# A change to a kernel

A Trainium2 kernel in Tile. Each change is traced through the code before it is run; then its result is given, and at the end why.

## The inputs

From the reference program:

~~~python
kernel_name = 'mk_seq_preln_d1_jaxref_r4_762ed8'
~~~

The reference program's inputs, by name, type and shape:

~~~text
L0_attn_x: float32 [8, 512, 256]
L0_attn_fWin: float32 [256, 1160]
L0_attn_fconvw: float32 [4, 1, 640]
L0_attn_fconvb: float32 [640]
L0_attn_fdtb: float32 [8]
L0_attn_fAlog: float32 [8]
L0_attn_fD: float32 [8]
L0_attn_fnormw: float32 [512]
L0_attn_fWout: float32 [512, 256]
L0_attn_bWin: float32 [256, 1160]
L0_attn_bconvw: float32 [4, 1, 640]
L0_attn_bconvb: float32 [640]
L0_attn_bdtb: float32 [8]
L0_attn_bAlog: float32 [8]
L0_attn_bD: float32 [8]
L0_attn_bnormw: float32 [512]
L0_attn_bWout: float32 [512, 256]
L0_attn_Wo: float32 [512, 256]
L0_attn_bo: float32 [256]
L0_ffn_W: float32 [256, 256]
L0_ffn_b: float32 [256]
L0_ffn_V_r: float32 [256, 32]
L0_ffn_C: float32 [256, 32]
~~~

## The kernel

This version passes the check below. Parts that the changes do not touch are left out, as marked.

~~~python
from contextlib import ExitStack
import concourse.bass as bass
import concourse.tile as tile
from concourse import mybir
from concourse.masks import make_identity
from concourse._compat import with_exitstack
F32 = mybir.dt.float32
AF = mybir.ActivationFunctionType
ALU = mybir.AluOpType
PSUM = bass.MemoryType.PSUM
DRAM = bass.MemoryType.DRAM
P = 128
NB, L, DM = 8, 512, 256
NC = L // P
DI = 512
NS = 64
NH, HD = 8, 64
NK = DM // P
NBLK = DI // P
DPROJ = 2 * DI + 2 * NS + NH
XBC0, DT0 = DI, 2 * DI + 2 * NS
NSG = 2
R = 32
EPS = 1e-5
# ... lines 25 to 42 left out
):
# ... lines 44 to 46 left out
    def pin():
        for i in traced[pinned["upto"]:]:
            if i.engine in pinned:
                tc.add_manual_dep(
                    i, pinned[i.engine].name,
                    mybir.DependencyInfo(mybir.DependencyClass.NoSync, mybir.DependencyReason.DATA),
                    reason="order",
                )
            pinned[i.engine] = i
        pinned["upto"] = len(traced)
    pe, dve, act, pool, sp = nc.tensor, nc.vector, nc.scalar, nc.gpsimd, nc.sync
    const = ctx.enter_context(tc.tile_pool(name="const", bufs=1))
    dram = ctx.enter_context(tc.tile_pool(name="dram", bufs=2, space=DRAM))
    p_seed = ctx.enter_context(tc.tile_pool(name="p_seed", bufs=1, space=PSUM))
    p_proj = ctx.enter_context(tc.tile_pool(name="p_proj", bufs=3, space=PSUM))
    p_tr = ctx.enter_context(tc.tile_pool(name="p_tr", bufs=2, space=PSUM))
    p_y = ctx.enter_context(tc.tile_pool(name="p_y", bufs=2, space=PSUM))
    xin = ctx.enter_context(tc.tile_pool(name="xin", bufs=2))
    seqp = ctx.enter_context(tc.tile_pool(name="seq", bufs=2))
    small = ctx.enter_context(tc.tile_pool(name="small", bufs=2))
    convp = ctx.enter_context(tc.tile_pool(name="conv", bufs=2))
    chp = ctx.enter_context(tc.tile_pool(name="chunk", bufs=2))
    outp = ctx.enter_context(tc.tile_pool(name="outp", bufs=2))
    def ps(p, shape, name):
        return p.tile(shape, F32, name=name, tag=p.name)
    xt = {}
    def load(b, chunks=1):
        xt[b] = xin.tile([P, NC, DM], F32, name=f"x_{b}", tag="x")
        for c in range(0, NC, NC // chunks):
            cs = slice(c, c + NC // chunks)
            sp.dma_start(out=xt[b][:, cs], in_=x[b].rearrange("(c p) d -> p c d", p=P)[:, cs])
    win_sb = const.tile([P, 2, NK, DT0], F32, name="win_sb")
    wdt = const.tile([P, NK, 2, 56], F32, name="wdt")
    conv_sb = const.tile([P, 2, NBLK + 1, 5], F32, name="conv_sb")
    normw_sb = const.tile([P, 2, NBLK], F32, name="normw_sb")
    bo_sb = const.tile([P, DM], F32, name="bo_sb")
    bf_sb = const.tile([P, DM], F32, name="bf_sb")
    dcol = const.tile([P, 2, NBLK], F32, name="dcol")
    dtb_col = const.tile([P, 1], F32, name="dtb_col")
    a_col = const.tile([P, 1], F32, name="a_col")
    def load_win(d, cols):
        sp.dma_start(out=win_sb[:, d, :, cols], in_=win[d].rearrange("(k p) n -> p k n", p=P)[:, :, cols])
    load(0, NC)
    for d in range(2):
        act.dma_start(out=conv_sb[:, d], in_=conv[d].rearrange("(k p) j -> p k j", p=P))
    load_win(0, slice(XBC0, DT0))
    load(1)
    load_win(1, slice(XBC0, DT0))
    pool.memset(wdt, 0.0)
    for d in range(2):
# ... lines 97 to 100 left out
        rows = slice(d * 64, (d + 1) * 64)
# ... lines 102 to 105 left out
    wd2 = const.tile([P, NK, 32], F32, name="wd2")
# ... lines 107 to 115 left out
        for two in range(2):
# ... lines 117 to 120 left out
    ident = const.tile([P, P], F32, name="ident")
    make_identity(nc, ident)
    seed = p_seed.tile([P, NC * P], F32, name="seed")
    zeros = const.tile([P, 1], F32, name="zeros")
    pool.memset(zeros, 0.0)
    neghalf = const.tile([P, NC], F32, name="neghalf")
    pool.memset(neghalf, -0.5)
    eps_col = const.tile([P, 1], F32, name="eps_col")
    pool.memset(eps_col, EPS / P)
    upto = const.tile([P, P + 1], F32, name="upto")
    pool.memset(upto, 1.0)
    onward = const.tile([P, P + 1], F32, name="onward")
    pool.memset(onward, 1.0)
    samed = const.tile([P, P], F32, name="samed")
# ... lines 135 to 137 left out
    fold = const.tile([P, 64], F32, name="fold")
    pool.tensor_tensor(fold, ident[:, :64], ident[:, 64:], ALU.add)
    wy = const.tile([P, 2, NBLK, DM], F32, name="wy")
    wf = const.tile([P, NK, DM], F32, name="wf")
    staged = {}
    def load_weights():
        for d in range(2):
            wot = chp.tile([P, NK, DI], F32, name=f"wot{d}", tag="lam", bufs=6)
            sp.dma_start(out=wot, in_=wout_t[d].rearrange("(k p) n -> p k n", p=P))
            wo_sb = chp.tile([P, NK, DM], F32, name=f"wo_sb{d}", tag="yg", bufs=12)
            sp.dma_start(out=wo_sb, in_=wo[d * DM:(d + 1) * DM].rearrange("(k p) n -> p k n", p=P))
            staged[d] = wot, wo_sb
        wt_sb = chp.tile([P, NK, DM], F32, name="wt_sb", tag="yg", bufs=12)
        sp.dma_start(out=wt_sb, in_=w_t.rearrange("(k p) n -> p k n", p=P))
        vt_sb = outp.tile([R, DM], F32, name="vt_sb", tag="xh2")
        sp.dma_start(out=vt_sb, in_=v_t)
        ct_sb = outp.tile([R, DM], F32, name="ct_sb", tag="xh2")
# ... lines 155 to 157 left out
        sp.dma_start(out=bf_sb, in_=b_ffn.to_broadcast([P, DM]))
    def prepare_wy(d, blks, aside=False):
        wot, wo_sb = staged[d]
        pw = ps(p_y, [P, 2, DM], f"pwy_{d}_{blks[0]}")
        for j, blk in enumerate(blks):
            for k in range(NK):
                pe.matmul(
                    pw[:, j, :], lhsT=wot[:, k, blk * P:(blk + 1) * P], rhs=wo_sb[:, k, :],
                    start=(k == 0), stop=(k == NK - 1),
                )
        for j, blk in enumerate(blks):
            to, scale = wy[:, d, blk, :], normw_sb[:, d, blk:blk + 1]
            if aside:
                act.activation(to, pw[:, j, :], AF.Copy, scale=scale)
            else:
                dve.tensor_scalar(to, pw[:, j, :], scale, None, ALU.mult)
    def prepare_wf():
        wt_sb, vt_sb, ct_sb = staged["ffn"]
        for k in range(NK):
            pw = ps(p_y, [P, DM], f"pwf_{k}")
            pe.matmul(pw, lhsT=vt_sb[:, k * P:(k + 1) * P], rhs=ct_sb, start=True, stop=True)
            dve.tensor_tensor(wf[:, k, :], pw, wt_sb[:, k, :], ALU.add)
    def statistics(src, n, name, only=None, mv=None):
        if mv is None:
            mv = small.tile([P, n, 2], F32, name=f"{name}_mv", tag=f"mv{n}")
        for c in range(n) if only is None else only:
            st = small.tile([P, 6], F32, name=f"{name}_st{c}", tag="st", bufs=4)
            dve.bn_stats(st, src[:, c, :])
            dve.bn_aggr(mv[:, c, :], st)
        return mv
    def inverse(mv, n, name):
        rs = small.tile([P, n], F32, name=f"{name}_rs", tag=f"lnrs{n}")
        pool.tensor_scalar(rs, mv[:, :, 1], 1.0, EPS, ALU.mult, ALU.add)
        pool.tensor_tensor(rs, rs, neghalf[:, :n], ALU.pow)
        return rs
    def scales(mv, n, name):
        rs = inverse(mv, n, name)
        nm = small.tile([P, n], F32, name=f"{name}_nm", tag=f"lnnm{n}")
        pool.tensor_tensor(nm, mv[:, :, 0], rs, ALU.mult)
        pool.tensor_scalar(nm, nm, -1.0, None, ALU.mult)
        return rs, nm
    seq = {b: {} for b in range(NB)}
    def stats1(b, c0):
        seq[b]["mv"] = statistics(xt[b], NC, f"ln1_{b}", range(c0, c0 + 2), seq[b].get("mv"))
    def scales1(b):
        seq[b]["rsnm"] = scales(seq[b].pop("mv"), NC, f"ln1_{b}")
    def norm1(b):
        rs, nm = seq[b].pop("rsnm")
        for c in range(NC):
            act.activation(
                xt[b][:, c, :], xt[b][:, c, :], AF.Identity, bias=nm[:, c:c + 1], scale=rs[:, c:c + 1]
            )
    def turn1(b, k):
        if k == 0:
            seq[b]["xhT"] = seqp.tile([P, NK, L], F32, name=f"xhT_{b}", tag="xhT", bufs=3)
        pt = ps(p_tr, [P, L], f"pxh_{b}_{k}")
        for c in range(NC):
            pe.transpose(pt[:, c * P:(c + 1) * P], xt[b][:, c, k * P:(k + 1) * P], ident)
        act.copy(seq[b]["xhT"][:, k, :], pt)
        if k == NK - 1:
            xt.pop(b)
    def sm(name, b0, shape=(P, P), bufs=1):
        return small.tile(list(shape), F32, name=f"{name}_{b0}", tag=name, bufs=bufs)
    F, W = slice(0, 64), slice(64, P)
    def softplus_v(b0, of):
        v, e = sm("v", b0) if b0 == 0 else of, sm("e", b0)
        act.activation(v, of, AF.Identity, bias=dtb_col[:, 0:1])
        act.activation(e, v, AF.Abs)
        act.activation(e, e, AF.Exp, scale=-1.0)
        return v, e
    def steps_raw(b0):
        half = L // 2
# ... lines 230 to 238 left out
        raw = convp.tile([P, half], F32, name=f"raw_{b0}", tag="raw", bufs=1)
        act.copy(raw, pd)
        rows = sm("v", b0)
        for d in range(2):
            for n, (i, j) in enumerate(quarters):
                for c in range(NC // 2):
                    r, o = d * 64 + ((j * (NC // 2) + c) * NSG + i) * NH, 32 * n + d * NH
                    sp.dma_start(out=rows[r:r + NH, :], in_=raw[o:o + NH, c * P:(c + 1) * P])
        return rows
    def steps_direct(pd, b0, i):
        for c in range(NC // 2):
            o = 24 - (c * NSG + i) * NH
            for k in range(NK):
                for n in range(4):
                    d, j = divmod(n, 2)
                    at = (j * (NC // 2) + c) * P
                    pe.matmul(
                        pd[32 * n:32 * (n + 1), :], lhsT=wdt[:, k, d, o:o + 32],
                        rhs=seq[b0 + i]["xhT"][:, k, at:at + P],
                        start=(i == 0 and c == 0 and k == 0), stop=(i == NSG - 1 and c == NC // 2 - 1 and k == NK - 1),
                        skip_group_check=True, tile_position=(0, 32 * n),
                    )
    class Steps:
        def __init__(self, b0, v, e):
            self.b0, self.v, self.e = b0, v, e
            self.r, self.dt = (sm(k, b0) for k in ("r", "dt"))
        def ratio(m):
            pzu = ps(p_proj if m.b0 else p_tr, [P, 2, P], f"pzu_{m.b0}")
            m.z, m.u = pzu[:, 0, :], pzu[:, 1, :]
            dve.tensor_scalar(m.z, m.e, 2.0, None, ALU.add)
            dve.reciprocal(m.r, m.z)
            dve.tensor_tensor(m.e, m.e, m.r, ALU.mult)
            dve.tensor_tensor(m.u, m.e, m.e, ALU.mult)
        def series(m):
            pol, u = m.r, m.u
            dve.tensor_scalar(pol, u, 1.0 / (2 * LOG1P_TERMS - 1), None, ALU.mult)
            for j in range(LOG1P_TERMS - 2, 0, -1):
                dve.scalar_tensor_tensor(pol, pol, 1.0 / (2 * j + 1), u, ALU.add, ALU.mult)
            dve.scalar_tensor_tensor(m.z, pol, 1.0, m.e, ALU.add, ALU.mult)
            dve.tensor_scalar(m.dt, m.v, 0.0, None, ALU.max)
            dve.scalar_tensor_tensor(m.dt, m.z, 2.0, m.dt, ALU.mult, ALU.add)
            dve.tensor_scalar(m.r, m.dt, a_col[:, 0:1], -1e30, ALU.mult, ALU.max)
        def exponential(m):
            m.da = m.v
            act.activation(m.da, m.r, AF.Exp)
        def decays(m):
            da = m.da
            dve.tensor_tensor_scan(upto[:, 1:], da, zeros.to_broadcast([P, P]), 1.0, ALU.mult, ALU.add)
            dve.tensor_tensor_scan(onward[:, P - 1::-1], da[:, ::-1], zeros.to_broadcast([P, P]), 1.0, ALU.mult, ALU.add)
            dve.memset(da[F, 0:1], 0.0)
            dve.memset(da[W, P - 1:P], 0.0)
            g = {}
            g["dat"] = dram.tile([P, P], F32, name=f"dat_{m.b0}", tag="dat")
            g["dec"] = dram.tile([P, P], F32, name=f"dec_{m.b0}", tag="dec")
# ... lines 293 to 297 left out
        def weigh(m):
            wl = m.e
            pool.tensor_tensor(wl[F], onward[F, 1:], m.dt[F], ALU.mult)
            pool.tensor_tensor(wl[W], upto[W, :P], m.dt[W], ALU.mult)
            seq[m.b0]["g"]["rows"] = m.dt, wl
    def steps_last(b0):
        g = seq[b0]["g"]
        last = g["last"] = sm("last", b0, (P, 64))
        act.activation(last[F], fold[F], AF.Copy, scale=upto[F, P:])
        act.activation(last[W], fold[W], AF.Copy, scale=onward[W, 0:1])
    def steps_by_token(b0):
        g = seq[b0]["g"]
        dt, wl = g.pop("rows")
        pt = ps(p_tr, [P, 2, P], f"pdw_{b0}")
        pe.transpose(pt[:, 0, :], dt, ident)
        pe.transpose(pt[:, 1, :], wl, ident)
        g["dw"] = sm("dw", b0, (P, 2, P), bufs=2)
        act.copy(g["dw"], pt)
    def steps_total(b0):
        g = seq[b0]["g"]
        pt = ps(p_tr, [P, NC, NSG * NH], f"ptot_{b0}")
        pe.matmul(pt.rearrange("p c j -> p (c j)"), lhsT=samed, rhs=g.pop("last"), start=True, stop=True)
        g["tot"] = sm("tot", b0, (P, NC, NSG * NH), bufs=2)
        act.copy(g["tot"][F], pt[F])
        act.copy(g["tot"][W], pt[W, ::-1, :])
    class Block:
        def __init__(self, b, d, blk):
            self.b, self.d, self.blk, self.s = b, d, blk, seq[b]
        def project(self, pool_of=None):
            b, d, blk, s = self.b, self.d, self.blk, self.s
            if ("xc", d) not in s and blk < NBLK:
                s["xc", d] = seqp.tile([P, NBLK, L], F32, name=f"xc_{b}_{d}", tag="xc", bufs=4)
            c0 = XBC0 + blk * P
            pp = self.pp = ps(pool_of or p_proj, [P, L], f"pp_{b}_{d}_{blk}")
            for k in range(NK):
                pe.matmul(
                    pp, lhsT=win_sb[:, d, k, c0:c0 + P], rhs=s["xhT"][:, k, :],
                    start=(k == 0), stop=(k == NK - 1),
                )
            if blk == NBLK:
                self.acc = convp.tile([P, L], F32, name=f"acc_{b}_{d}", tag="acc")
            else:
                self.acc = s["xc", d][:, blk, :]
            self.w = conv_sb[:, d, blk, :]
        def tap(self):
            act.activation(self.acc, self.pp, AF.Identity, bias=self.w[:, 4:5], scale=self.w[:, 3:4])
        def convolve(self):
            for j in range(1, 4):
                to, of = slice(j, L), slice(0, L - j)
                if self.d:
                    to, of = of, to
                dve.scalar_tensor_tensor(
                    self.acc[:, to], self.pp[:, of], self.w[:, 3 - j:4 - j], self.acc[:, to],
                    ALU.mult, ALU.add,
                )
        def convolve_aside(self):
            for j in range(1, 4):
                to, of = slice(j, L), slice(0, L - j)
                if self.d:
                    to, of = of, to
                tmp = chp.tile([P, L], F32, name=f"tmp_{self.b}_{self.d}_{self.blk}_{j}", tag="yg", bufs=12)
                act.activation(tmp[:, to], self.pp[:, of], AF.Copy, scale=self.w[:, 3 - j:4 - j])
                pool.tensor_tensor(self.acc[:, to], self.acc[:, to], tmp[:, to], ALU.add)
        def silu(self):
            b, d, s = self.b, self.d, self.s
            if self.blk < NBLK:
                act.activation(self.acc, self.acc, AF.Silu)
                return
            if "bb" not in s:
                s["bb"] = seqp.tile([P, NC, P], F32, name=f"bb_{b}", tag="bb")
                s["cc"] = seqp.tile([P, NC, P], F32, name=f"cc_{b}", tag="cc")
            bs, cs = slice(0, NS), slice(NS, P)
            for to, rows in ((s["bb"], bs), (s["cc"], cs)):
                half = to[d * NS:(d + 1) * NS]
                act.activation(
                    half if d == 0 else half[:, ::-1, :],
                    self.acc[rows, :].rearrange("p (c t) -> p c t", c=NC), AF.Silu,
                )
    def tokenwise_b(b, pool_of=None):
        s = seq[b]
        pt = ps(pool_of or p_tr, [P, NC, P], f"pbn_{b}")
        for c in range(NC - 1):
            pe.transpose(pt[:, c, :], s["bb"][:, c, :], ident)
        s["bn"] = seqp.tile([P, NC - 1, P], F32, name=f"bn_{b}", tag="bn")
        act.copy(s["bn"], pt[:, :NC - 1, :])
    def hb(ap):
        return ap.rearrange("p (h e) -> p h e", h=NH)
    class Gates:
        def __init__(self, b, c2):
            self.s, self.name, self.pz = seq[b], f"{b}_{c2}", {}
            self.c0 = (2 * c2, NC - 2 - 2 * c2)
            self.s["gates", c2] = self
            self.sz = chp.tile([P, 2, NBLK, 2, P], F32, name=f"sz_{self.name}", tag="sz")
        def of(self, d, second):
            return self.sz[:, d, :, second, :]
        def project(self, d, half):
            cols = slice(self.c0[d] * P, (self.c0[d] + 2) * P)
            pz = self.pz[d, half] = ps(p_proj, [P, 2, 2 * P], f"pz_{self.name}_{d}_{half}")
            for j in range(2):
                blk = 2 * half + j
                for k in range(NK):
                    pe.matmul(
                        pz[:, j, :], lhsT=win_sb[:, d, k, blk * P:(blk + 1) * P],
                        rhs=self.s["xhT"][:, k, cols], start=(k == 0), stop=(k == NK - 1),
                    )
        def silu(self, d, half):
            pz = self.pz.pop((d, half))
            to = self.sz[:, d, 2 * half:2 * half + 2]
            act.activation(
                to if d == 0 else to[:, :, ::-1, :], pz.rearrange("p b (c t) -> p b c t", c=2), AF.Silu
            )
        def project_one(self, d, second):
            n = self.c0[d] + (second if d == 0 else 1 - second)
            pz = self.pz[d, second] = ps(p_proj, [P, NBLK, P], f"pz_{self.name}_{d}_{second}")
            for blk in range(NBLK):
                for k in range(NK):
                    pe.matmul(
                        pz[:, blk, :], lhsT=win_sb[:, d, k, blk * P:(blk + 1) * P],
                        rhs=self.s["xhT"][:, k, n * P:(n + 1) * P], start=(k == 0), stop=(k == NK - 1),
                    )
        def silu_one(self, d, second):
            act.activation(self.of(d, second), self.pz.pop((d, second)), AF.Silu)
    class Pair:
        def __init__(self, b, c):
            self.b, self.c, self.s = b, c, seq[b]
            self.cn = (c, NC - 1 - c)
            self.tcol = [slice(n * P, (n + 1) * P) for n in self.cn]
            self.name = f"{b}_{c}"
            self.r0 = [d * 64 + (n * NSG + self.s["i"]) * NH for d, n in enumerate(self.cn)]
            self.xdt, self.xw = {}, {}
        def tile(self, tag, shape, bufs=2, d=""):
            return chp.tile(list(shape), F32, name=f"{tag}_{self.name}_{d}", tag=tag, bufs=bufs)
        def fetch(m):
            m.lam = [m.tile("lam", (P, NH, P), 6, d) for d in range(2)]
            for d in range(2):
                sp.dma_start(out=m.lam[d].rearrange("p h t -> p (h t)"), in_=m.spread("dat", d, P))
        def fetch_dec(m):
            if m.c:
                m.dec = m.tile("dec", (P, NH, P))
                for d in range(2):
                    sp.dma_start(
                        out=m.dec[d * NS:(d + 1) * NS].rearrange("p h t -> p (h t)"),
                        in_=m.spread("dec", d, NS),
                    )
        def spread(m, key, d, rows):
            of = m.s["g"][key][m.r0[d]:m.r0[d] + NH, :]
            return of.rearrange("h t -> (h t)").unsqueeze(0).to_broadcast([rows, NH * P])
        def scale_c(m):
            if m.c:
                pool.tensor_tensor(
                    m.dec, m.dec, m.s["cc"][:, m.c, :].unsqueeze(1).to_broadcast([P, NH, P]), ALU.mult
                )
        def scan(m, d):
            for a in range(2):
                lam = m.lam[d].rearrange("p (a h) t -> p a (h t)", a=2)[:, a, :]
                sd = seed
                if d:
                    lam, sd = lam[:, ::-1], seed[:, ::-1]
                dve.tensor_tensor_scan(lam, lam, sd, 0.0, ALU.mult, ALU.add)
        def silu_x(m, d):
            x = m.s["xc", d][:, :, m.tcol[d]]
            act.activation(x, x, AF.Silu)
        def turn(m, d, pool_of=None):
            pt = ps(pool_of or p_tr, [P, DI], f"pxs_{m.name}_{d}")
            for blk in range(NBLK):
                pe.transpose(pt[:, blk * P:(blk + 1) * P], m.s["xc", d][:, blk, m.tcol[d]], ident)
            m.xw[d] = m.tile("xs", (P, DI), 4, d)
            act.copy(m.xw[d], pt)
        def scale_x(m, d):
            dw = m.s["g"]["dw"]
            cols = slice(m.r0[d], m.r0[d] + NH)
            m.xdt[d] = m.tile("xdt", (P, DI), 4, d)
            for j, to in ((0, m.xdt[d]), (1, m.xw[d])):
                if j == 0 or m.c < NC - 1:
                    pool.tensor_tensor(
                        hb(to), hb(m.xw[d]), dw[:, j, cols].unsqueeze(2).to_broadcast([P, NH, HD]), ALU.mult
                    )
        def cb(m):
            m.pcb = [ps(p_tr, [P, P], f"cb_{m.name}_{d}") for d in range(2)]
            for d in range(2):
                for u in range(2):
                    rows, us = slice(d * NS, (d + 1) * NS), slice(u * 64, (u + 1) * 64)
                    pe.matmul(
                        m.pcb[d][us, :], lhsT=m.s["bb"][rows, m.c, us], rhs=m.s["cc"][rows, m.c, :],
                        start=True, stop=True,
                    )
        def mix(m, d):
            dve.tensor_tensor(
                m.lam[d], m.lam[d], m.pcb[d].unsqueeze(1).to_broadcast([P, NH, P]), ALU.mult
            )
        def skip(m, d):
            yg = m.s["yg", d, m.cn[d]] = m.tile("yg", (P, NBLK, P), 12, d)
            for blk in range(NBLK):
                act.activation(
                    yg[:, blk, :], m.s["xc", d][:, blk, m.tcol[d]], AF.Copy, scale=dcol[:, d, blk:blk + 1]
                )
        def decay_state(m):
            if 0 < m.c < NC - 1:
                tot = m.s["g"]["tot"][:, m.c, m.s["i"] * NH:(m.s["i"] + 1) * NH]
                m.h_new = m.tile("h", (P, DI))
                pool.tensor_tensor(
                    hb(m.h_new), hb(m.s["h"]), tot.unsqueeze(2).to_broadcast([P, NH, HD]), ALU.mult
                )
        def outputs(m):
            m.py = [ps(p_y, [P, NBLK, P], f"py_{m.name}_{d}") for d in range(2)]
            def add(d, h, lhsT, rhs, first, last):
                blk, two = divmod(h, 2)
                pe.matmul(
                    m.py[d][two * HD:(two + 1) * HD, blk, :], lhsT=lhsT, rhs=rhs, start=first, stop=last,
                    skip_group_check=True,
                )
            order = [(d, 2 * blk + two) for blk in range(NBLK) for d in range(2) for two in range(2)]
            if m.c:
                for d, h in order:
                    rows = slice(d * NS, (d + 1) * NS)
                    add(d, h, m.s["h"][rows, h * HD:(h + 1) * HD], m.dec[rows, h, :], h < 2, False)
            for d in range(2):
                for h in range(NH):
                    add(d, h, m.xdt[d][:, h * HD:(h + 1) * HD], m.lam[d][:, h, :], m.c == 0 and h < 2, h >= NH - 2)
        def add_state(m):
            if m.c == NC - 1:
                return
            pst = m.pst = ps(p_proj, [P, DI], f"pst_{m.name}")
            for d in range(2):
                rows = slice(d * NS, (d + 1) * NS)
                pe.matmul(pst[rows, :], lhsT=m.s["bn"][:, m.c, rows], rhs=m.xw[d], start=True, stop=True)
        def new_state(m):
            if m.c == NC - 1:
                return
            if m.c == 0:
                m.h_new = m.tile("h", (P, DI))
                act.copy(m.h_new, m.pst)
            else:
                dve.tensor_tensor(m.h_new, m.h_new, m.pst, ALU.add)
            m.s["h"] = m.h_new
        def evict(m, d):
            yg = m.s["yg", d, m.cn[d]]
            dve.tensor_tensor(yg, m.py[d], yg, ALU.add)
        def gates(m, d):
            return m.s["gates", m.c // 2].of(d, m.c % 2)
        def times_gate(m, d):
            yg = m.s["yg", d, m.cn[d]]
            pool.tensor_tensor(yg, yg, m.gates(d), ALU.mult)
        def square(m, d):
            act.activation(m.gates(d), m.s["yg", d, m.cn[d]], AF.Square)
        def norm_sum(m):
            m.ss = ps(p_tr, [P, 2, P], f"ss_{m.name}")
            for d in range(2):
                pe.transpose(m.ss[:, d, :], m.gates(d)[:, 0, :], ident)
        def norm_mean(m):
            m.rs = small.tile([P, 2], F32, name=f"rms_{m.name}", tag="rms", bufs=8)
            for d in range(2):
                act.activation(
                    m.ss[:, d, :], m.ss[:, d, :], AF.Identity, bias=eps_col[:, 0:1], scale=1.0 / DI,
                    accum_out=m.rs[:, d:d + 1],
                )
        def norm_power(m):
            pool.tensor_tensor(m.rs, m.rs, neghalf[:, :2], ALU.pow)
            for d in range(2):
                m.s["rs", d, m.cn[d]] = m.rs[:, d:d + 1]
        def presum(m):
            sq = m.s["gates", m.c // 2].sz[:, :, :, m.c % 2, :]
            pool.tensor_tensor(sq[:, :, :2], sq[:, :, :2], sq[:, :, 2:], ALU.add)
            pool.tensor_tensor(sq[:, :, 0], sq[:, :, 0], sq[:, :, 1], ALU.add)
    class Tail:
        def __init__(self, b, c):
            self.b, self.c, self.s, self.name = b, c, seq[b], f"{b}_{c}"
            self.last = (b, c) == (NB - 1, NC - 1)
            self.adds = dve if begin[ends.index((b, c))] in range(n - NC, n) else pool
            self.rows = slice(c * P, (c + 1) * P)
        def load(t):
            t.x1 = outp.tile([P, 1, DM], F32, name=f"x1_{t.name}", tag="x1", bufs=4)
            sp.dma_start(out=t.x1[:, 0, :], in_=x[t.b, t.rows, :])
        def bias1(t):
            t.adds.tensor_tensor(t.x1[:, 0, :], t.x1[:, 0, :], bo_sb, ALU.add)
        def project(t):
            if t.last:
                t.pm = [ps(p_proj, [P, DM], f"pm_{t.name}_{d}") for d in range(2)]
            else:
                at = begin[ends.index((t.b, t.c))]
                pm = ps(p_proj if at >= n - NC and (t.b, t.c) != (NB - 1, 2) else p_y, [P, 2, DM], f"pm_{t.name}")
                t.pm = [pm[:, d, :] for d in range(2)]
            for d in range(2):
                yg = t.s.pop(("yg", d, t.c))
                for blk in range(NBLK):
                    pe.matmul(
                        t.pm[d], lhsT=yg[:, blk, :], rhs=wy[:, d, blk, :],
                        start=(blk == 0), stop=(blk == NBLK - 1),
                    )
        def residual(t):
            for d in range(2):
                dve.scalar_tensor_tensor(
                    t.x1[:, 0, :], t.pm[d], t.s["rs", d, t.c], t.x1[:, 0, :], ALU.mult, ALU.add
                )
            t.mv = statistics(t.x1, 1, f"ln2_{t.name}")
        def scales(t):
            t.rs, t.nm = scales(t.mv, 1, f"ln2_{t.name}")
        def norm2(t):
            t.xh = outp.tile([P, DM], F32, name=f"xh2_{t.name}", tag="xh2")
            act.activation(t.xh, t.x1[:, 0, :], AF.Identity, bias=t.nm, scale=t.rs)
        def norm2_v(t):
            rs = inverse(t.mv, 1, f"ln2_{t.name}")
            t.xh = outp.tile([P, DM], F32, name=f"xh2_{t.name}", tag="xh2")
            dve.tensor_scalar(t.xh, t.x1[:, 0, :], t.mv[:, 0, 0:1], rs, ALU.subtract, ALU.mult)
        def bias2(t):
            t.adds.tensor_tensor(t.x1[:, 0, :], t.x1[:, 0, :], bf_sb, ALU.add)
        def turn(t):
            pt = ps(p_tr, [P, NK, P], f"pxt_{t.name}")
            for k in range(NK):
                pe.transpose(pt[:, k, :], t.xh[:, k * P:(k + 1) * P], ident)
            t.xT = outp.tile([P, NK, P], F32, name=f"xT_{t.name}", tag="xT")
            act.copy(t.xT, pt)
        def ffn(t):
            t.pf = ps(p_proj if t.b == NB - 1 and t.c in (0, 3) else p_y, [P, DM], f"pf_{t.name}")
            for k in range(NK):
                pe.matmul(t.pf, lhsT=t.xT[:, k, :], rhs=wf[:, k, :], start=(k == 0), stop=(k == NK - 1))
        def add_ffn(t):
            dve.tensor_tensor(t.x1[:, 0, :], t.pf, t.x1[:, 0, :], ALU.add)
        def store(t):
            sp.dma_start(out=out[t.b, t.rows, :], in_=t.x1[:, 0, :])
    blocks = [(d, blk) for blk in [NBLK, *range(NBLK)] for d in range(2)]
    first = {key: Block(0, *key) for key in blocks}
    load_weights()
    xh = xt[0]
    halves = []
    for c0 in range(0, NC, 2):
        mv = statistics(xh[:, c0:c0 + 2], 2, f"ln1_0_{c0}")
        halves.append((mv, inverse(mv, 2, f"ln1_0_{c0}")))
    for half, (mv, rs) in enumerate(halves):
        for j in range(2):
            c = 2 * half + j
            dve.tensor_scalar(xh[:, c, :], xh[:, c, :], mv[:, j, 0:1], rs[:, j:j + 1], ALU.subtract, ALU.mult)
    seq[0]["xhT"] = seqp.tile([P, NK, L], F32, name="xhT_0", tag="xhT", bufs=3)
    pt = [ps(p_tr, [P, L], f"pxh_0_{k}") for k in range(NK)]
    for c in range(NC):
        for k in range(NK):
            pe.transpose(pt[k][:, c * P:(c + 1) * P], xh[:, c, k * P:(k + 1) * P], ident)
    act.copy(seq[0]["xhT"][:, 0, :], pt[0])
    dve.tensor_copy(seq[0]["xhT"][:, 1, :], pt[1])
    xt.pop(0)
    load(2)
    def projected(*key):
        first[key].project(p_y if key[1] in (2, 3) else None)
    def tap(*key):
        first[key].tap()
    def conv(*key):
        first[key].convolve()
    for j in range(NC):
        act.copy(seed[:, j * P:(j + 1) * P], ident)
# ... lines 647 to 649 left out
    scales1(1)
    projected(0, NBLK)
    tap(0, NBLK)
    projected(0, 0)
    conv(0, NBLK)
    tap(0, 0)
    projected(0, 1)
    norm1(1)
    pdt = ps(p_y, [P, P], "pdt_0")
    steps_direct(pdt, 0, 0)
    tap(0, 1)
    projected(0, 2)
    for k in range(NK):
# ... lines 663 to 681 left out
    st.weigh()
    order = [(b, c) for b in range(NB) for c in range(NC)]
    n = len(order)
    pairs = {i: Pair(*order[i]) for i in range(2)}
    for i in range(2):
        pairs[i].fetch()
        pairs[i].fetch_dec()
    q = pairs[0]
    projected(1, 1)
    tap(1, 1)
    conv(1, NBLK)
    first[1, 1].convolve_aside()
    projected(1, 2)
    tap(1, 2)
    conv(1, 0)
    projected(1, 3)
    tap(1, 3)
    first[1, 3].convolve_aside()
    q.silu_x(0)
    first[0, NBLK].silu()
    gates = Gates(0, 0)
    gates.project_one(0, 0)
    gates.project_one(1, 0)
    steps_by_token(0)
    q.turn(0)
    conv(1, 2)
    q.scale_x(0)
    first[1, NBLK].silu()
    q.silu_x(1)
    ahead = Block(1, *blocks[0])
    ahead.project()
    prepare_wy(0, (0, 1), True)
    q.turn(1, p_y)
    q.cb()
    q.scan(0)
    q.scan(1)
    gates.silu_one(0, 0)
    q.scale_x(1)
    prepare_wy(0, (2, 3), True)
    tokenwise_b(0, p_y)
    pairs[1].silu_x(0)
    gates.silu_one(1, 0)
    pairs[1].silu_x(1)
    q.skip(0)
# ... lines 726 to 729 left out
    todo = {}
    for b in range(1, NB):
        if b == 1:
            share = ((0, 0, 4), (0, 1, 3), (0, 2, 3))
        else:
            share = ((b - 2, 3, 3), (b - 1, 0, 3), (b - 1, 1, 1), (b - 1, 2, 3))
        k = 0
# ... lines 737 to 743 left out
    def when(t, *what):
        for one in t if isinstance(t, list) else [t]:
            if one is not None:
                for w in what:
                    if w:
                        getattr(one, w)()
    def begun(at):
        return [tails[j] for j in range(n) if begin[j] == at]
    def gated(i):
        ones = []
        if i < NC - 1:
            b, c = order[i + 1]
            g = seq[b]["gates", c // 2] if c % 2 else Gates(b, c // 2)
            ones += [(g.project_one, g.silu_one, d, c % 2) for d in range(2)]
        d = i % 2
        b, c = order[min(i + 2 - d, n - 1)]
        if NC - 2 <= i < n - 2:
            g = seq[b]["gates", c // 2] if d else Gates(b, c // 2)
            ones += [(g.project, g.silu, d, half) for half in range(2)]
        return ones
    st = raw = late = before = None
    for i in range(n):
# ... lines 766 to 768 left out
        gates = None
        def gate(j):
            nonlocal gates
            if gates is None:
                gates = gated(i)
            if j < len(gates):
                gates[j][0](*gates[j][2:])
        def gate_silu(j):
            if j < len(gates):
                gates[j][1](*gates[j][2:])
        work = todo.get((b, c), [])
        work = work + [None] * (4 - len(work))
        even = b % NSG == 0
        ahead = b + 2 if even else b + 1
        if i + 2 < n:
            if not (st and not even and c == 2):
                pairs[i + 2] = Pair(*order[i + 2])
                pairs[i + 2].fetch()
        if (c == 0 if even else c == 1) and b + 3 < NB:
            load(b + 3)
        when(t0, "scales")
        hold = q is not None and c == NC - 1
        if work[0] is None or hold:
            when(t0, "norm2")
        if b:
            p.decay_state()
            if q:
                q.scale_c()
        p.outputs()
        early = q is not None and b == NB - 1
        if early:
            q.scan(0)
        for d in range(2):
            p.evict(d)
            p.times_gate(d)
        p.add_state()
        p.new_state()
        if q:
            q.turn(0)
            if not hold:
                q.turn(1)
        if hold:
            when(before, "norm_sum", "norm_mean")
            when(late, "silu")
        elif work[0] is not None:
            when(t0, "norm2")
        when(work[0], "project" if i else None, "tap")
        if hold:
            if work[0] is None:
                gate(0)
            q.turn(1)
        if not q:
            when(t[:1], "bias1", "project")
        when(t0, "turn")
        if not hold:
            when(before, "norm_sum", "norm_mean")
        for d in range(2):
            p.square(d)
        if even and c in (1, 3) and ahead < NB:
            norm1(ahead + (c == 3))
        if not hold:
            when(late, "silu")
        if st and not even and c == 2:
            st.exponential()
        if q:
            if not hold or work[0] is not None:
                gate(0)
            q.cb()
            gate_silu(0)
            if i == 0:
                steps_last(0)
            for d in range(2):
                q.scale_x(d)
        when(t0, "bias2")
        if q:
            if not early:
                q.scan(0)
            q.scan(1)
            q.skip(0)
        when(work[0], "convolve", "silu")
        if i == 0:
            prepare_wy(1, (0, 1))
        if q:
            q.mix(0)
            q.mix(1)
        if st and not even and c == 2:
            st.decays()
            steps_last(ahead)
            pairs[i + 2] = Pair(*order[i + 2])
            pairs[i + 2].fetch()
        when(t0, "ffn", "add_ffn")
        when(t if q else t[1:], "bias1")
        when(before, "norm_power")
        if q and not b:
            q.scale_c()
        p.presum()
        if st and not even and c == 2:
            st.weigh()
        for one in t:
            if q or one is not t[0]:
                when(one, "project")
            when(one, "residual")
        if even and 1 <= c <= 2 and ahead + 1 < NB:
            stats1(ahead + 1, 2 * c - 2)
        if even and c == 0 and ahead < NB:
            stats1(ahead, 2)
            if b == 0:
                stats1(ahead, 0)
            scales1(ahead)
        if not even and c == 3 and b + 3 < NB:
            stats1(b + 3, 0)
        if even and c == 2 and ahead + 1 < NB:
            scales1(ahead + 1)
        when(work[1], "project", "tap")
        if i == 0:
            prepare_wy(1, (2, 3))
        elif i == 1:
            prepare_wf()
        when(work[1], "convolve")
        if not even and c == 3 and ahead < NB:
            steps_total(ahead)
        if raw is not None and c == 1:
            st = Steps(b + 1, *softplus_v(b + 1, raw))
            raw = None
# ... lines 893 to 898 left out
        if i == 0:
            steps_total(0)
        if even and c in (1, 3) and ahead < NB:
            turn1(ahead + (c == 3), 0)
            turn1(ahead + (c == 3), 1)
        if b == 0:
            when(work[2:], "project", "tap")
# ... lines 906 to 923 left out
        late, before = work[2:] if i else work[1:], p
# ... lines 925 to 952 left out
def kernel(**inputs):
# ... lines 954 to 957 left out
    def both(name):
        return [g[f"L0_attn_f{name}"], g[f"L0_attn_b{name}"]]
# ... lines 960 to 977 left out
    args = [
        nc.dram_tensor(k, v.shape, mybir.dt.from_np(v.dtype), kind="ExternalInput").ap()
        for k, v in arrays.items()
    ]
    args.append(nc.dram_tensor("out_0_dram", (NB, L, DM), F32, kind="ExternalOutput").ap())
# ... lines 983 to 987 left out
~~~

## The check

Each version is built for the chip and then run in the instruction-level simulator with its race detector on. The run must end, and the outputs must be finite and agree with the reference within bounds. A version can fail by a data race, a semaphore race, a deadlock, NaN or inf, wrong values, a read of memory that it has not written, or a refusal by the build. The simulator fills memory that was never written with NaN and refuses most reads of bytes that still belong to an earlier tile. Tile gives a tile its slot at its first write; tiles of one tag take their slots in the order in which the code first writes them, while other ready work may be reordered; a deadlock over slots is found when the kernel is built.

## Change 1, to the kernel above

~~~diff
--- before.py
+++ after.py
@@ -58,7 +58,7 @@
     const = ctx.enter_context(tc.tile_pool(name="const", bufs=1))
     dram = ctx.enter_context(tc.tile_pool(name="dram", bufs=2, space=DRAM))
     p_seed = ctx.enter_context(tc.tile_pool(name="p_seed", bufs=1, space=PSUM))
-    p_proj = ctx.enter_context(tc.tile_pool(name="p_proj", bufs=3, space=PSUM))
+    p_work = [ctx.enter_context(tc.tile_pool(name=f"p_work{k}", bufs=1, space=PSUM)) for k in range(3)]
     p_tr = ctx.enter_context(tc.tile_pool(name="p_tr", bufs=2, space=PSUM))
     p_y = ctx.enter_context(tc.tile_pool(name="p_y", bufs=2, space=PSUM))
     xin = ctx.enter_context(tc.tile_pool(name="xin", bufs=2))
@@ -69,6 +69,12 @@
     outp = ctx.enter_context(tc.tile_pool(name="outp", bufs=2))
     def ps(p, shape, name):
         return p.tile(shape, F32, name=name, tag=p.name)
+    clock, free = [0.0], [0.0] * 3
+    def ps_work(shape, name, long, held):
+        k = min(range(3), key=lambda j: free[j])
+        clock[0] = max(clock[0], free[k]) + long
+        free[k] = clock[0] + held
+        return ps(p_work[k], shape, name)
     xt = {}
     def load(b, chunks=1):
         xt[b] = xin.tile([P, NC, DM], F32, name=f"x_{b}", tag="x")
@@ -263,7 +269,7 @@
             self.b0, self.v, self.e = b0, v, e
             self.r, self.dt = (sm(k, b0) for k in ("r", "dt"))
         def ratio(m):
-            pzu = ps(p_proj if m.b0 else p_tr, [P, 2, P], f"pzu_{m.b0}")
+            pzu = ps_work([P, 2, P], f"pzu_{m.b0}", 0.0, 7.0) if m.b0 else ps(p_tr, [P, 2, P], "pzu_0")
             m.z, m.u = pzu[:, 0, :], pzu[:, 1, :]
             dve.tensor_scalar(m.z, m.e, 2.0, None, ALU.add)
             dve.reciprocal(m.r, m.z)
@@ -323,12 +329,14 @@
     class Block:
         def __init__(self, b, d, blk):
             self.b, self.d, self.blk, self.s = b, d, blk, seq[b]
-        def project(self, pool_of=None):
+        def project(self, pool_of=None, held=4.0):
             b, d, blk, s = self.b, self.d, self.blk, self.s
             if ("xc", d) not in s and blk < NBLK:
                 s["xc", d] = seqp.tile([P, NBLK, L], F32, name=f"xc_{b}_{d}", tag="xc", bufs=4)
             c0 = XBC0 + blk * P
-            pp = self.pp = ps(pool_of or p_proj, [P, L], f"pp_{b}_{d}_{blk}")
+            pp = self.pp = ps(pool_of, [P, L], f"pp_{b}_{d}_{blk}") if pool_of else ps_work(
+                [P, L], f"pp_{b}_{d}_{blk}", 1.8, held
+            )
             for k in range(NK):
                 pe.matmul(
                     pp, lhsT=win_sb[:, d, k, c0:c0 + P], rhs=s["xhT"][:, k, :],
@@ -392,7 +400,7 @@
             return self.sz[:, d, :, second, :]
         def project(self, d, half):
             cols = slice(self.c0[d] * P, (self.c0[d] + 2) * P)
-            pz = self.pz[d, half] = ps(p_proj, [P, 2, 2 * P], f"pz_{self.name}_{d}_{half}")
+            pz = self.pz[d, half] = ps_work([P, 2, 2 * P], f"pz_{self.name}_{d}_{half}", 1.8, 1.3)
             for j in range(2):
                 blk = 2 * half + j
                 for k in range(NK):
@@ -408,7 +416,7 @@
             )
         def project_one(self, d, second):
             n = self.c0[d] + (second if d == 0 else 1 - second)
-            pz = self.pz[d, second] = ps(p_proj, [P, NBLK, P], f"pz_{self.name}_{d}_{second}")
+            pz = self.pz[d, second] = ps_work([P, NBLK, P], f"pz_{self.name}_{d}_{second}", 1.8, 1.3)
             for blk in range(NBLK):
                 for k in range(NK):
                     pe.matmul(
@@ -458,7 +466,7 @@
             x = m.s["xc", d][:, :, m.tcol[d]]
             act.activation(x, x, AF.Silu)
         def turn(m, d, pool_of=None):
-            pt = ps(pool_of or p_tr, [P, DI], f"pxs_{m.name}_{d}")
+            pt = ps(pool_of, [P, DI], f"pxs_{m.name}_{d}") if pool_of else ps_work([P, DI], f"pxs_{m.name}_{d}", 0.5, 0.8)
             for blk in range(NBLK):
                 pe.transpose(pt[:, blk * P:(blk + 1) * P], m.s["xc", d][:, blk, m.tcol[d]], ident)
             m.xw[d] = m.tile("xs", (P, DI), 4, d)
@@ -498,26 +506,30 @@
                 pool.tensor_tensor(
                     hb(m.h_new), hb(m.s["h"]), tot.unsqueeze(2).to_broadcast([P, NH, HD]), ALU.mult
                 )
-        def outputs(m):
+        def add(m, d, h, lhsT, rhs, first, last):
+            blk, two = divmod(h, 2)
+            pe.matmul(
+                m.py[d][two * HD:(two + 1) * HD, blk, :], lhsT=lhsT, rhs=rhs, start=first, stop=last,
+                skip_group_check=True,
+            )
+        def outputs_of_state(m):
             m.py = [ps(p_y, [P, NBLK, P], f"py_{m.name}_{d}") for d in range(2)]
-            def add(d, h, lhsT, rhs, first, last):
-                blk, two = divmod(h, 2)
-                pe.matmul(
-                    m.py[d][two * HD:(two + 1) * HD, blk, :], lhsT=lhsT, rhs=rhs, start=first, stop=last,
-                    skip_group_check=True,
-                )
-            order = [(d, 2 * blk + two) for blk in range(NBLK) for d in range(2) for two in range(2)]
             if m.c:
-                for d, h in order:
-                    rows = slice(d * NS, (d + 1) * NS)
-                    add(d, h, m.s["h"][rows, h * HD:(h + 1) * HD], m.dec[rows, h, :], h < 2, False)
-            for d in range(2):
-                for h in range(NH):
-                    add(d, h, m.xdt[d][:, h * HD:(h + 1) * HD], m.lam[d][:, h, :], m.c == 0 and h < 2, h >= NH - 2)
+                for blk in range(NBLK):
+                    for d in range(2):
+                        for h in (2 * blk, 2 * blk + 1):
+                            rows = slice(d * NS, (d + 1) * NS)
+                            m.add(d, h, m.s["h"][rows, h * HD:(h + 1) * HD], m.dec[rows, h, :], h < 2, False)
+        def outputs_within(m, d):
+            clock[0] += 1.5
+            for h in range(NH):
+                m.add(
+                    d, h, m.xdt[d][:, h * HD:(h + 1) * HD], m.lam[d][:, h, :], m.c == 0 and h < 2, h >= NH - 2
+                )
         def add_state(m):
             if m.c == NC - 1:
                 return
-            pst = m.pst = ps(p_proj, [P, DI], f"pst_{m.name}")
+            pst = m.pst = ps_work([P, DI], f"pst_{m.name}", 1.0, 1.2)
             for d in range(2):
                 rows = slice(d * NS, (d + 1) * NS)
                 pe.matmul(pst[rows, :], lhsT=m.s["bn"][:, m.c, rows], rhs=m.xw[d], start=True, stop=True)
@@ -541,7 +553,7 @@
         def square(m, d):
             act.activation(m.gates(d), m.s["yg", d, m.cn[d]], AF.Square)
         def norm_sum(m):
-            m.ss = ps(p_tr, [P, 2, P], f"ss_{m.name}")
+            m.ss = ps_work([P, 2, P], f"ss_{m.name}", 0.3, 1.3)
             for d in range(2):
                 pe.transpose(m.ss[:, d, :], m.gates(d)[:, 0, :], ident)
         def norm_mean(m):
@@ -572,10 +584,11 @@
             t.adds.tensor_tensor(t.x1[:, 0, :], t.x1[:, 0, :], bo_sb, ALU.add)
         def project(t):
             if t.last:
-                t.pm = [ps(p_proj, [P, DM], f"pm_{t.name}_{d}") for d in range(2)]
+                t.pm = [ps_work([P, DM], f"pm_{t.name}_{d}", 1.8, 2.0) for d in range(2)]
             else:
                 at = begin[ends.index((t.b, t.c))]
-                pm = ps(p_proj if at >= n - NC and (t.b, t.c) != (NB - 1, 2) else p_y, [P, 2, DM], f"pm_{t.name}")
+                mine = at >= n - NC and (t.b, t.c) != (NB - 1, 2)
+                pm = ps_work([P, 2, DM], f"pm_{t.name}", 3.5, 2.0) if mine else ps(p_y, [P, 2, DM], f"pm_{t.name}")
                 t.pm = [pm[:, d, :] for d in range(2)]
             for d in range(2):
                 yg = t.s.pop(("yg", d, t.c))
@@ -602,13 +615,14 @@
         def bias2(t):
             t.adds.tensor_tensor(t.x1[:, 0, :], t.x1[:, 0, :], bf_sb, ALU.add)
         def turn(t):
-            pt = ps(p_tr, [P, NK, P], f"pxt_{t.name}")
+            pt = ps_work([P, NK, P], f"pxt_{t.name}", 0.3, 1.0)
             for k in range(NK):
                 pe.transpose(pt[:, k, :], t.xh[:, k * P:(k + 1) * P], ident)
             t.xT = outp.tile([P, NK, P], F32, name=f"xT_{t.name}", tag="xT")
             act.copy(t.xT, pt)
         def ffn(t):
-            t.pf = ps(p_proj if t.b == NB - 1 and t.c in (0, 3) else p_y, [P, DM], f"pf_{t.name}")
+            mine = t.b == NB - 1 and t.c in (0, 3)
+            t.pf = ps_work([P, DM], f"pf_{t.name}", 1.0, 1.0) if mine else ps(p_y, [P, DM], f"pf_{t.name}")
             for k in range(NK):
                 pe.matmul(t.pf, lhsT=t.xT[:, k, :], rhs=wf[:, k, :], start=(k == 0), stop=(k == NK - 1))
         def add_ffn(t):
@@ -794,15 +808,21 @@
             p.decay_state()
             if q:
                 q.scale_c()
-        p.outputs()
+        p.outputs_of_state()
+        if q and i:
+            q.cb()
+        p.add_state()
+        for d in range(2):
+            p.outputs_within(d)
+        if q and not i:
+            q.cb()
         early = q is not None and b == NB - 1
         if early:
             q.scan(0)
+        p.new_state()
         for d in range(2):
             p.evict(d)
             p.times_gate(d)
-        p.add_state()
-        p.new_state()
         if q:
             q.turn(0)
             if not hold:
@@ -812,7 +832,9 @@
             when(late, "silu")
         elif work[0] is not None:
             when(t0, "norm2")
-        when(work[0], "project" if i else None, "tap")
+        if work[0] and i:
+            work[0].project(held=6.0)
+        when(work[0], "tap")
         if hold:
             if work[0] is None:
                 gate(0)
@@ -833,7 +855,6 @@
         if q:
             if not hold or work[0] is not None:
                 gate(0)
-            q.cb()
             gate_silu(0)
             if i == 0:
                 steps_last(0)
@@ -879,7 +900,9 @@
             stats1(b + 3, 0)
         if even and c == 2 and ahead + 1 < NB:
             scales1(ahead + 1)
-        when(work[1], "project", "tap")
+        if work[1]:
+            work[1].project(held=3.0)
+        when(work[1], "tap")
         if i == 0:
             prepare_wy(1, (2, 3))
         elif i == 1:
~~~

### Trace

1. The hunks, in order.
   - Pools: `p_proj` (3 PSUM banks, one tag) becomes `p_work[0..2]`, each `bufs=1`.
   - `ps_work`: a build-time model picks the pool by the smallest `free`.
   - `ratio`: `pzu` for `b0 > 0` uses `ps_work`.
   - `Block.project`: `pp` uses `ps_work(1.8, held)`, default `held=4.0`.
   - `Gates.project` and `project_one`: `pz` uses `ps_work(1.8, 1.3)`.
   - `Pair.turn`: without `pool_of`, `pt` leaves `p_tr` for `ps_work(0.5, 0.8)`.
   - `outputs` is split into `outputs_of_state` and `outputs_within`; `add` becomes a method.
   - `add_state`, `norm_sum`, `Tail.project`, `Tail.turn` and `ffn`: `ps_work` in place of `p_proj` or `p_tr`.
   - Main loop: `cb` and `add_state` are earlier, `new_state` is before `evict`, and the `held` values are 6.0 and 3.0.

2. Bank total: seed 1, work 3, `p_tr` 2, `p_y` 2, so 8 banks. The largest work tile is `[P, L]` fp32, 512 × 4 = 2048 bytes, one bank. The Trainium skill, "PSUM — Partial Sum Buffer", gives 8 banks of 2 KiB per partition. Space fits exactly.

3. Does the split of `outputs` damage accumulation? For `c > 0`, h = 0 and h = 1 start the two 64-partition halves in the state pass, and `outputs_within` passes `m.c == 0 and h < 2`, which is False. For `c == 0` only the second pass runs, starting at h = 0 and 1. The intervening `cb` and `add_state` write other banks. The flags are the same as before.

4. Does the earlier `new_state` overwrite an operand? `outputs_of_state` reads `m.s["h"]`; `new_state` writes `m.h_new`, a tile made in `decay_state`, and only then rebinds `s["h"]`. `add_state` reads `bn` and `m.xw`, both available before this loop position. No value changes.

5. Does the earlier `q.cb()` read `bb` or `cc` before they exist? `blocks` starts with the two NBLK blocks. For b = 1 the first share is at (0, 0), and `cb` for (1, 0) runs at (0, 3). For b ≥ 2 the first share is at (b−2, 3), and `cb` runs at (b−1, 3). Their `silu` calls come iterations earlier. Both `pcb` tiles hold the two `p_tr` banks until `mix`. The printed allocations in between (`turn`, `norm_sum`, `Tail.turn`) have moved to `p_work`, so nothing printed wants `p_tr` there.

6. With three slots under one tag, any released slot could serve. Now each tile is bound to one bank at trace time. A poor estimate makes a first write wait for one particular tile's readers, even while another bank is free. The allocations therefore need running by hand from the prologue.
   - (0,NBLK): bank 0, clock 1.8, free0 5.8.
   - (0,0): bank 1, clock 3.6, free1 7.6.
   - (0,1): bank 2, clock 5.4, free2 9.4.
   - (0,2) goes to `p_y`.

7. Part of the prologue is left out. The later `conv(1, NBLK)` and `conv(1, 0)` need (1,NBLK) and (1,0) projected there. `projected` gives both no `pool_of`, so both call `ps_work`, and their mutual order does not change the arithmetic. `ratio` with `b0 == 0` stays in `p_tr`.
   - First of them: bank 0, clock max(5.4, 5.8) + 1.8 = 7.6, free0 11.6.
   - Second: bank 1, clock 9.4, free1 13.4.
   - `projected(1, 1)`: bank 2, clock 11.2, free2 15.2.

8. Next come the first gates.
   - `gates.project_one(0, 0)`: free is [11.6, 13.4, 15.2], so bank 0. Clock is 13.4, free0 14.7.
   - `gates.project_one(1, 0)`: free is [14.7, 13.4, 15.2], so bank 1. Clock is 15.2, free1 16.5.
   - `q.turn(0)`: free is [14.7, 16.5, 15.2], so bank 0.

   Bank 0 now holds `pz_0_0_0_0`. Its only reader is `gates.silu_one(0, 0)`, which is written after `q.turn(0)`, `q.silu_x(1)`, `q.turn(1, p_y)`, `q.cb()` and both scans. The model supposed 1.3 units of holding, but the code reads it far later. Bank 2 had its last reader, `first[1, 1].convolve_aside()`, already behind it.

9. What does that wait close over? The transposes of `q.turn(0)` are PE's first write of the new bank-0 tile and need `pz_0_0_0_0` released, so they wait for the ScalarE `silu_one(0, 0)`. `act.copy(m.xw[d], pt)` in the same `turn` waits for the transposes. In code order that copy precedes `silu_one(0, 0)` on ScalarE. If ScalarE keeps code order, the chain is transpose → silu → copy → transpose, a cycle.

10. Is ScalarE order kept? `pin()` walks `traced[pinned["upto"]:]`. It adds a dependency on the previous instruction of that engine, then runs `pinned[i.engine] = i` for every instruction. One call therefore chains every engine over all that was traced since `upto`. The initial `upto` and the calls are in lines left out. If the prologue is covered, the edge copy → silu is fixed and the cycle is certain. If it is not, the ready `silu_one` may be placed first and the wait resolves. The old code had no such wait, because `turn(0)` used `p_tr` while the gates used `p_proj`.

11. Continuation into i = 0.
    - After `turn(0)`: clock 15.7, free0 16.5. `ahead.project` takes bank 2, clock 17.5, free2 21.5.
    - `add_state`: bank 0, clock 18.5, free0 19.7. The two `outputs_within` calls bring the clock to 21.5.
    - `q.turn(0)`: bank 1, clock 22.0, free1 22.8. `q.turn(1)`: bank 0, clock 22.5, free0 23.3.
    - `gate(0)`: bank 2, still read by the later `convolve` of `ahead`.

    The DVE work before that `convolve` is the scans, which need `lam` and `seed` and no later PE result. `tap` precedes `gate_silu(0)` on ScalarE. That wait resolves as a stall.

12. Can the last tail's two `pm` tiles lock? Even in one bank, `residual` for d = 0 reads only the first `pm` and `x1`, and follows no DVE work that needs the second. It cannot close a cycle. `norm_sum` and `Tail.turn` have their readers directly behind them, before any further PE dependence.

13. Weighing: PSUM flags, state order and early `cb` hold up. Reuse of a tile still in use would be ordered by Tile, so no race or stale read is expected. The leading fault is bank 0 being given to `q.turn(0)` before `silu_one(0, 0)`. With per-engine order pinned over the prologue, which the form of `pin` suggests but the printed lines do not fully prove, the build should find a slot deadlock. The forecast is a deadlock, the remaining doubt being the unseen pin calls.

Verdict before the run: it deadlocks (chance of passing: 36 in 100).

### Result

The version deadlocked.

~~~text
DeadlockException: Deadlock detected!
Tile pxs_0_0_0_454 (needed by I-455, InstMatmult from kernel.py::471) is waiting for a slot of tag 'p_work0' of pool 'p_work0' (bufs=1); all of that tag's slots are held by pz_0_0_0_0_431.
Tile lam_0_2_0_530 (needed by I-532, InstDMACopy from kernel.py::441) is waiting for a slot of tag 'lam' of pool 'chunk' (bufs=6); all of that tag's slots are held by lam_0_0_0_378, lam_0_0_1_379, lam_0_1_0_382, lam_0_1_1_383, wot0_159, wot1_163.
If the tiles on a line above must be live at the same time, raise bufs= for their tag or give some of them another tag.
  line 1006, in kernel: with tile.TileContext(nc) as tc:
~~~

## Trying a fix

Steps 8 and 9 found it: pxs_0_0_0 waits for tag p_work0, held by pz_0_0_0_0, since silu_one(0, 0) follows. The lam_0_2_0 wait, with six slots held, is likely a consequence. Each prologue gate needs its reader beside its projection; ahead needs the loop's held value.

~~~diff
--- before.py
+++ after.py
@@ -716,5 +716,7 @@
     gates = Gates(0, 0)
     gates.project_one(0, 0)
+    gates.silu_one(0, 0)
     gates.project_one(1, 0)
+    gates.silu_one(1, 0)
     steps_by_token(0)
     q.turn(0)
@@ -724,5 +726,5 @@
     q.silu_x(1)
     ahead = Block(1, *blocks[0])
-    ahead.project()
+    ahead.project(held=6.0)
     prepare_wy(0, (0, 1), True)
     q.turn(1, p_y)
@@ -730,10 +732,8 @@
     q.scan(0)
     q.scan(1)
-    gates.silu_one(0, 0)
     q.scale_x(1)
     prepare_wy(0, (2, 3), True)
     tokenwise_b(0, p_y)
     pairs[1].silu_x(0)
-    gates.silu_one(1, 0)
     pairs[1].silu_x(1)
     q.skip(0)
~~~

Both gate tiles now have their reader written before `q.turn(0)`, so its wait points backwards. `ahead` still takes bank 2, now with free2 at 23.5; at i = 0 `gate(0)` then takes bank 1 (22.8), whose transposes are already copied. Values and space totals stay the same. The risk is a second slot cycle around `pzu` or the late projections in left-out lines, which makes a pass likely but not certain. Chance of passing: 77 in 100.

The patched version passed the check.

The pass confirms the first cause: with both gate readers before `q.turn(0)`, the reported cycle is gone, though the patched version was not run on a chip. It cures the fault and keeps the one-bank pools. It gives up the later place of the gates' silu on ScalarE. "`ahead` needs the loop's held value" is false: bank 2 is its choice anyway, and step 11 finds the later wait a stall. Likewise `silu_one(1, 0)` already preceded bank 1's reuse. No part of the patch was run alone.

## Why change 1 failed

A one-slot tag frees only when its holder's last access, read or write, has finished, so that no access to the holder may depend on the new tile. The rule follows from the check's text on slots and from the code. Before the change, `turn` drew from `p_tr` and the gates from `p_proj`, so the late silu never stood in the way of the transposes. The edge on ScalarE is likely the order set by `pin()`, whose calls are not printed.

On a chip. The build stops while the instructions are being ordered, so no program exists and nothing reaches a chip.

The trace in hindsight. The forecast of the trace was right, and for the reported cause. Steps 8 and 9 decided it. The clocks and free times of steps 6, 7, 8 and 11 recount exactly. Three statements are false in part. Step 11 names only the scans as the DVE work before the `convolve` of `ahead`, but the two `p.evict(d)` also come before it and read `m.py` from PE; their matmuls are written before `gate(0)`, so its conclusion stands. Step 12 says that `residual` for d = 0 reads only the first `pm` and `x1`, but it also reads `t.s["rs", d, t.c]`, which comes from `norm_sum` on PE through `norm_mean` and `norm_power`, so its claim that no cycle can close is not shown by the printed lines. Step 4 says that `m.h_new` is made in `decay_state`, but for `m.c == 0` `new_state` makes it itself; its conclusion about the operand stands.

Step 7 rested on a partly unseen prologue, and the message agrees with its bank count. Step 10 left the `pin()` calls open; the deadlock shows that the silu was not placed first, though not which edge held it. Steps 3 to 5 and 12, which found no fault, were not tested by the failing build; the patched version passes with the same lines in place there. The stall of step 11 was not tested by either run: in the patched version `gate(0)` takes bank 1 instead of bank 2.

To carry over. When a shared multi-slot PSUM pool becomes one-slot pools chosen by a build-time estimate, run the chooser by hand and check that no access to each bank's previous tile, its last reader above all, depends on the new tile, whether through data or through the order kept on an engine.
